# Autocorrelation attention, residual, layer normalisation and an expert-adapted linear layer

A Trainium2 kernel in raw Bass, and a series of changes to it. Each change is traced through the code, then its result is given.

The kernel cuts 8 batches of 512 positions by 2048 columns into 64 chunks of 256 columns and works through numbered windows, one chunk per window, with each engine running its own instruction stream. SP loads and stores, ScalarE normalises and moves spectra, GpSimd folds halves together, TensorE multiplies by the fold matrices into `ps`, and VectorE multiplies spectra, keeps the largest lags and forms their weights. Finished chunks go to the `parts` scratch in HBM; from window 9 on, tiles of 128 rows, loaded into `rows[w % 2]` a window ahead, get the attention part added, are normalised and are split into two F16 halves. Those halves feed the linear layer, whose adapted weight is prepared from window 1 on and whose products run from window `LAG` = 14. Every order between engines and DMAs is a counted semaphore, and the small buffers are reused in turn by chunk or window number.

## The inputs

The reference program's inputs, by name, type and shape:

~~~text
x: float32 [8, 512, 2048]
ctx_4096: float32 [8, 512, 2048]
L0_ffn_W: float32 [2048, 2048]
L0_ffn_bias: float32 [2048]
L0_ffn_A: float32 [16, 16, 2048]
L0_ffn_Bf: float32 [16, 2048, 16]
L0_ffn_coeffs: float32 [16]
L0_ffn_scales: float32 [16]
~~~

## The kernel

This version passes the check below. Parts that the changes do not touch are left out, as marked.

~~~python
from contextlib import ExitStack
import numpy as np
import concourse.bass as bass
from concourse import mybir
F32 = mybir.dt.float32
F16 = mybir.dt.float16
I32 = mybir.dt.int32
ALU = mybir.AluOpType
ACT = mybir.ActivationFunctionType
AX = mybir.AxisListType
T = 128
BATCH, L, D = 8, 512, 2048
TB = L // T
WC = 512
CH = 256
CHUNKS = D // CH
N = BATCH * CHUNKS
SUB = CH // T
XB, VB, LB = 3, 2, 5
LAG, KQ, WR = 14, 4, 3
UNFOLD_FROM = 8
PW, PREPARED = 4, 8
TOPK = int(2 * np.log(L))
KEPT2 = TOPK - 8
NEG = -3.0e38
EPS = 1e-5
ROWS = BATCH * L
TILES = ROWS // T
OT = D // T
DB = D // T
EXPERTS, RANK = 16, 16
ER = EXPERTS * RANK // T
W_SCALE = 2.0 ** 14
H_SCALE = 2.0 ** 10
LAG_SCALE = 2.0 ** 12
EXP_BITS = 0x7F800000
INV_BITS = 0x7F000000
ROOT_BITS = 0x5F3759DF
LINKS, TILE_LINKS, ROOT_LINKS = 12, 9, 14
def position_order():
    p = np.arange(T)
    return np.concatenate([p, 2 * T - 1 - p, 2 * T + p, L - 1 - p])
def lag_order():
    n = np.arange(1, T)
    return np.concatenate([[T], n, [0], 2 * T - n])
# ... lines 46 to 77 left out
def lags_of(weights):
    return weights.rearrange("p (h a l) -> p h a l", h=2, a=2)
def at_least(engine, sem, value):
    if isinstance(value, int) and value <= 0:
        return
    engine.wait_ge(sem, value)
def wait_apart(nc, engine, sem, value, cell):
    at_least(engine, sem, value)
    nc.vector.memset(cell, 0.0)
def inverse_root(nc, dve, veps, root, sq, out, gain, link, base):
    nc.vector.tensor_scalar(root.bitcast(I32), veps.bitcast(I32), -0.5, float(ROOT_BITS), ALU.mult, ALU.add
                            ).then_inc(link, 1)
    for i in range(3):
# ... lines 91 to 103 left out
        op.then_inc(link, 1)
def inverse_root_of_tile(nc, dve, veps, root, sq, out, gain, link, base):
    nc.vector.tensor_scalar(root.bitcast(I32), veps.bitcast(I32), -0.5, float(ROOT_BITS), ALU.mult, ALU.add
                            ).then_inc(link, 1)
# ... lines 108 to 120 left out
class Shared:
    def __init__(self, nc, ctx, x, values, consts):
        sb = lambda name, shape, dt=F32: ctx.enter_context(nc.sbuf_tensor(name, shape, dt))
        sem = lambda name: ctx.enter_context(nc.semaphore(name))
# ... lines 125 to 139 left out
    def load_x(self, sp, n):
        sp.dma_start(self.xs[n % XB][:, :, :], chunk_of(self.x, n)).then_inc(self.x_in[n % XB], 16)
    def load_v(self, sp, n):
        sp.dma_start(self.vs[n % VB][:, :, :], chunk_of(self.values, n)).then_inc(self.v_in[n % VB], 16)
        sp.dma_start(self.last[n % LB][:, :], last_row_of(self.values, n).partition_broadcast(T)
                     ).then_inc(self.last_in[n % LB], 16)
    def load_fold(self, sp):
        sp.dma_start(self.fold[:], self.consts["fold"]).then_inc(self.const_in[0], 16)
    def load_matrices(self, sp):
        for name, dst in (("inv", self.inv), ("lags", self.lags), ("ident16", self.ident16), ("out", self.outm)):
            sp.dma_start(dst[:], self.consts[name]).then_inc(self.const_in[1], 16)
def columns_of(n):
    return slice((n % CHUNKS) * CH, (n % CHUNKS + 1) * CH)
def chunk_of(dram, n):
    return dram[n // CHUNKS, :, columns_of(n)].rearrange("(k p) d -> p k d", p=T)
def parts_of(dram, n):
    return dram[n // CHUNKS, :, :, columns_of(n)].rearrange("k p d -> p k d")
def last_row_of(dram, n):
    return dram[n // CHUNKS, 3 * T, columns_of(n)]
def flow(nc, shared, x, W, A, Bf, coeffs, scales, parts, x1s, hrow, bias, whi, wlo, wscale, out):
# ... lines 160 to 164 left out
    with ExitStack() as ctx:
        sb = lambda name, shape, dt=F32: ctx.enter_context(nc.sbuf_tensor(name, shape, dt))
        sem = lambda name: ctx.enter_context(nc.semaphore(name))
# ... lines 168 to 175 left out
        with ExitStack() as early:
            pre = lambda name, shape, dt=F32: early.enter_context(nc.sbuf_tensor(name, shape, dt))
# ... lines 178 to 236 left out
        ps = ctx.enter_context(nc.psum_tensor("a_ps", [T, 4, 2, CH], F32))
        f_ps = ctx.enter_context(nc.psum_tensor("f_ps", [T, TB, WC], F32))
# ... lines 239 to 323 left out
        x_link = sem("p_x_link")
        w_in = [sem(f"f_w_in{i}") for i in range(WR)]
        w_read = sem("f_w_read")
        h_in = [sem(f"f_h_in{i}") for i in range(4)]
        h_out = sem("f_h_out")
        x1_out = sem("f_x1_out")
        attn_in = sem("f_attn_in")
        row_added = sem("f_row_added")
        bn_done = sem("f_bn_done")
        mv_done = sem("f_mv_done")
        f_var_done = sem("f_var_done")
        f_link = sem("f_link")
        f_gain_done = sem("f_gain_done")
        f_shift_done = sem("f_shift_done")
# ... lines 338 to 349 left out
        block = ctx.enter_context(nc.Block())
        def stats_tile(w):
            if 1 <= w <= 4:
                return w - 1
            if w >= 5 and (w - 5) % CHUNKS < 4 and (w - 5) // CHUNKS < BATCH - 2:
                return TB * ((w - 5) // CHUNKS + 1) + (w - 5) % CHUNKS
            return None
        def rows_job(w):
            return sum(stats_tile(i) is not None or row_tile(i) is not None for i in range(w % 2, w + 1, 2))
        def row_tile(w):
            if w >= 9 and (w - 9) % CHUNKS < 4 and (w - 9) // CHUNKS < BATCH:
                return TB * ((w - 9) // CHUNKS) + (w - 9) % CHUNKS
            return None
        def product_window(w):
            b, i = divmod(w - LAG, CHUNKS)
            return (b, i) if 0 <= b < BATCH else None
        def folded_once(n):
            return UNFOLD_FROM <= n < LAG
        def turned_by_dma(n):
            at = product_window(n)
            return n < N and at is not None
        def halved_odd(n):
            return turned_by_dma(n)
        def odd_joins(n):
            return SUB * sum(halved_odd(i) for i in range(n))
        def dma_turns(n):
            return sum(turned_by_dma(i) for i in range(n))
        def finished_group(w):
            at = product_window(w - 1)
            return 4 * at[0] + at[1] // 2 if at and at[1] % 2 else None
        @block.sync
        def _(sp):
            def load_x(n):
                if n < N:
                    at_least(sp, q_mm, 2 * (n - XB + 1))
                    shared.load_x(sp, n)
            def load_v(n):
                if n >= N:
                    return
                at_least(sp, v_mm, 2 * (n - VB + 1))
                at_least(sp, z_added, n - LB + 1)
                shared.load_v(sp, n)
            def load_rows(w):
                m, r = stats_tile(w), row_tile(w)
                if m is None and r is None:
                    return
                at_least(sp, rows_done, sum(stats_tile(i) is not None for i in range(w - 1)))
                at_least(sp, lo_done, sum(row_tile(i) is not None for i in range(w - 1)))
                at_least(sp, pw_summed, 2 * min(w - 2, PREPARED))
                source = r if m is None else m + TB
                sp.dma_start(rows[w % 2][:, :], x_rows[source * T:(source + 1) * T, :]).then_inc(rows_in[w % 2], 16)
            def load_attn(r, early):
                if r >= TILES:
                    return
                at_least(sp, row_added, r)
                if r == 0 and early:
                    sp.wait_ge(delta_mm, TB * OT)
                cols = slice(0, D) if r % TB else slice(0, D - CH) if early else slice(D - CH, D)
                sp.wait_ge(parts_out, 16 * (CHUNKS * (r // TB + 1) - (r % TB == 0 and early)))
                sp.dma_start(attn[:, cols], part_rows[r * T:(r + 1) * T, cols]).then_inc(attn_in, 16)
            def store_parts(n):
                sp.wait_ge(out_moved, n + 1)
                sp.dma_start(parts_of(parts, n), so[:, :, :]).then_inc(parts_out, 16)
            def turn_weights(n):
                at_least(sp, w0_mm, 2 * n)
                for part, written in enumerate((scaled, w_low)):
                    sp.wait_ge(written, SUB * (n + 1))
                    sp.dma_start_transpose(w_lag[:, part, :, :], w_row[:, part, :, :].rearrange("p g l -> p (g l)")
                                           ).then_inc(w_dma, 16)
            def store_x1(w, r):
                sp.wait_ge(row_added, r + 1)
                sp.dma_start(x1s[r * T:(r + 1) * T, :], rows[w % 2][:, :]).then_inc(x1_out, 16)
            def store_h(r):
                sp.wait_ge(hi_done, r + 1)
                sp.dma_start(hrow[0, r * T:(r + 1) * T, :], row_hi[:, :]).then_inc(h_out, 16)
                sp.wait_ge(lo_done, r + 1)
                sp.dma_start(hrow[1, r * T:(r + 1) * T, :], row_lo[:, :]).then_inc(h_out, 16)
            def unit_read(u):
# ... lines 428 to 430 left out
                if q == 3:
                    sp.wait_ge(product_mm, TB * (g + 1))
                else:
                    sp.wait_ge(w_read, 3 * g + q + 1)
            def load_weights(u):
# ... lines 436 to 442 left out
            def load_h(b, q):
                if b >= BATCH:
                    return
                unit_read(16 * (b - 1) + 12 + q)
                sp.wait_ge(h_out, 32 * TB * (b + 1))
                cols = slice(q * KQ * T, (q + 1) * KQ * T)
                for dst, part in ((h_hi, 0), (h_lo, 1)):
                    sp.dma_start_transpose(dst[q][:, :, :], hrow[part, b * L:(b + 1) * L, cols]).then_inc(h_in[q], 16)
            def load_group(g):
                if g >= 4 * BATCH:
                    return
                b, cols = g // 4, slice(g % 4 * WC, (g % 4 + 1) * WC)
                at_least(sp, y_done, TB * g)
                sp.dma_start(scale_sb[:, :], wscale[cols].partition_broadcast(T)).then_inc(scale_in, 16)
                at_least(sp, bias_added, g)
                sp.dma_start(bias_sb[:, :], bias[cols].partition_broadcast(T)).then_inc(bias_in, 16)
                at_least(sp, out_out, 16 * g)
                sp.wait_ge(x1_out, 16 * TB * (b + 1))
                sp.dma_start(x1p[:, :, :], x1s[b * L:(b + 1) * L, cols].rearrange("(i p) d -> p i d", p=T)
                             ).then_inc(x1p_in, 16)
            def store_group(g):
                b, cols = g // 4, slice(g % 4 * WC, (g % 4 + 1) * WC)
                if g == 4 * BATCH - 1:
                    for t in range(TB):
                        sp.wait_ge(y_added, TB * g + t + 1)
                        sp.dma_start(out[b, t * T:(t + 1) * T, cols], x1p[:, t, :]).then_inc(out_out, 16)
                    return
                sp.wait_ge(y_added, TB * (g + 1))
                sp.dma_start(out[b, :, cols].rearrange("(i p) d -> p i d", p=T), x1p[:, :, :]).then_inc(out_out, 16)
            def load_tile(n):
                if n >= OT:
# ... lines 474 to 481 left out
            def turn_high(n):
                sp.wait_ge(p_hi_done, n + 1)
                at_least(sp, p_hi_out, 16 * (n - 1))
                sp.dma_start_transpose(p_hi_t[n % 2][:, :, :], p_hi[n % 2][:, :]).then_inc(p_hi_turned, 16)
            def turn_low(n):
                sp.wait_ge(p_lo_done, n + 1)
                at_least(sp, p_lo_out, 16 * n)
                sp.dma_start_transpose(p_lo_t[:, :, :], p_lo[n % 2][:, :]).then_inc(p_lo_turned, 16)
            def tile_of(dram, n):
                return dram[:, n // TB, :, n % TB].rearrange("p q k o -> p q (k o)")
            def store_high(n):
                sp.wait_ge(p_hi_turned, 16 * (n + 1))
                sp.dma_start(tile_of(whi, n), p_hi_t[n % 2][:, :, :].rearrange("p (q k) o -> p q (k o)", k=KQ)
                             ).then_inc(p_hi_out, 16)
# ... lines 496 to 499 left out
            def load_first_rows(k, dst):
                sp.dma_start(dst, x_rows[k * T:(k + 1) * T, :]).then_inc(px_in[k], 16)
# ... lines 502 to 511 left out
            shared.load_x(sp, 1)
            sp.dma_start(b_in_sb, Bf.rearrange("e (p i) r -> p e (i r)", i=OT)).then_inc(b_in, 16)
            per = EXPERTS // ER
            for h in range(ER):
# ... lines 516 to 526 left out
            for w in range(windows + 1):
                r, g, at = row_tile(w), finished_group(w), product_window(w)
                made = 1 < w <= PREPARED + 1
                unit = 2 * (w - LAG)
                if 0 < w <= PREPARED:
                    load_rows(w + 1)
                load_x(w + 3)
                if r is not None and r % TB == 0:
                    load_attn(r, False)
                if made:
                    turn_high(2 * w - 4)
                if at:
                    load_weights(unit + 2)
                if at and at[1] == 0 and at[0] > 0:
                    for q in range(2, 4):
                        load_h(at[0], q)
                if g is not None:
                    store_group(g)
                    load_group(g + 1)
                if row_tile(w - 1) is not None:
                    store_h(row_tile(w - 1))
                if w > PREPARED:
                    load_rows(w + 1)
                if at and at[1] == 7:
                    for q in range(2):
                        load_h(at[0] + 1, q)
                if r is not None:
                    store_x1(w, r)
                    if r % TB < TB - 1:
                        load_attn(r + 1, True)
                if made:
                    store_high(2 * w - 4)
                    turn_low(2 * w - 4)
                    load_tile(2 * w - 4 + PW)
                    turn_high(2 * w - 3)
                    store_low(2 * w - 4)
                if w == LAG - 1:
                    sp.wait_ge(p_hi_out, 16 * OT)
                    sp.wait_ge(p_lo_out, 16 * OT)
                    sp.wait_ge(scale_out, 16 * OT)
                    load_weights(0)
                    load_weights(1)
# ... lines 569 to 583 left out
                if w == PREPARED + 2:
                    turn_low(OT - 1)
                    store_low(OT - 1)
                if PREPARED + 1 <= w < PREPARED + 1 + TB:
                    for n in range(TB * (w - PREPARED - 1), TB * (w - PREPARED)):
                        sp.dma_start(wscale[n * T:(n + 1) * T].unsqueeze(1), down[:, n:n + 1]).then_inc(scale_out, 16)
                if 1 <= w <= N:
                    store_parts(w - 1)
                if w >= CHUNKS and w % CHUNKS == 0 and w // CHUNKS <= BATCH:
                    load_attn(TB * (w // CHUNKS - 1), True)
            sp.wait_ge(out_out, 16 * (4 * BATCH - 1 + TB))
        @block.tensor
        def _(pe):
            def fold_matmul(pair, j, k, source):
                return nc.tensor.matmul(ps[:, pair, j, :], fold[:, k, :], source, start=True, stop=True)
            def fold_two(pair, j, terms):
                for i, (k, source) in enumerate(terms):
                    mm = nc.tensor.matmul(ps[:, pair, j, :], fold[:, k, :], source, start=(i == 0), stop=(i == 1))
                return mm
            def values(n):
                pe.wait_ge(v_folded, n + 1)
                at_least(pe, w0_used, 2 * (n - 1))
                if folded_once(n):
                    fold_two(2, 0, ((0, tv[:, 0, :]), (0, tv[:, 1, :])))
                    fold_two(2, 1, ((2, tv[:, 2, :]), (4, tv[:, 3, :]))).then_inc(v_mm, 1)
                    fold_two(3, 0, ((1, tv[:, 2, :]), (1, tv[:, 3, :])))
                    fold_two(3, 1, ((3, tv[:, 0, :]), (5, tv[:, 1, :]))).then_inc(v_mm, 1)
                    return
                v = vs[n % VB]
                fold_matmul(2, 0, 0, v[:, 0, :])
                fold_matmul(2, 1, 2, v[:, 3, :]).then_inc(v_mm, 1)
                fold_matmul(3, 0, 1, v[:, 1, :])
                fold_matmul(3, 1, 3, v[:, 2, :]).then_inc(v_mm, 1)
            def upper(n):
                pe.wait_ge(v_moved, n + 1)
                fold_matmul(2, 0, 0, tv[:, 1, :])
                fold_matmul(2, 1, 2, tv[:, 3, :]).then_inc(u_mm, 1)
                pe.wait_ge(v_patched, n + 1)
                fold_matmul(3, 0, 1, tv[:, 3, :])
                fold_matmul(3, 1, 3, tv[:, 1, :]).then_inc(u_mm, 1)
            def queries(n):
                pe.wait_ge(q_folded, n + 1)
# ... lines 626 to 736 left out
            def delta(n, j):
                at_least(pe, pw_added, TB * (n - 1) + j + 1)
                for h in range(ER):
                    mm = nc.tensor.matmul(f_ps[:, j, :], bt_sb[:, h, n * T:(n + 1) * T],
                                          a_sb[:, h, j * WC:(j + 1) * WC], start=(h == 0), stop=(h == ER - 1))
                mm.then_inc(delta_mm, 1)
            def fill(w, at, i):
                if i < 3 and 1 <= w <= PREPARED:
# ... lines 745 to 757 left out
            for w in range(windows):
# ... lines 759 to 783 left out
                fill(w, at, 6)
                if w < N and not turned_by_dma(w):
                    turn_weights(w)
                if w > 0:
# ... lines 788 to 791 left out
        def _(act):
            def copy(out, source, **how):
                return nc.scalar.activation(out, source, ACT.Copy, **how)
            def normalise(n):
                if n >= N:
                    return
                act.wait_ge(shared.x_in[n % XB], 16 * (n // XB + 1))
                at_least(act, stat_done, n // CHUNKS)
                gain = stat[:, n // CHUNKS % 2]
                for k in range(TB):
                    op = nc.scalar.activation(xs[n % XB][:, k, :], xs[n % XB][:, k, :], ACT.Identity,
                                              bias=gain[:, 1, k:k + 1], scale=gain[:, 0, k:k + 1])
                op.then_inc(q_normed, 1)
            def double_last(n):
# ... lines 806 to 810 left out
            def raise_upper(n):
                act.wait_ge(w1_used, 2 * (n + 1))
                copy(tu[0:1, 0, :], last[n % LB][0:1, :], scale=L * LAG_SCALE).then_inc(u_raised, 1)
            def raise_lower(n):
                act.wait_ge(w0_used, 2 * (n + 1))
                copy(tf[0:1, 0, :], last[n % LB][0:1, :], scale=L * LAG_SCALE).then_inc(f_raised, 1)
            def statistics(w):
# ... lines 818 to 827 left out
                nc.scalar.activation(row[:, :], row[:, :], ACT.Square, bias=minus_mean[:, k:k + 1],
                                     accum_out=squares[:, k:k + 1]).then_inc(rows_done, 1)
            def move_spectrum(n, dst, mm, moved, patched):
                act.wait_ge(mm, 2 * n + 1)
# ... lines 832 to 838 left out
            def move_values(n):
                at_least(act, w0_used, 2 * (n - 1))
                move_spectrum(n, vk[n % 2], v_mm, v_moved, v_patched)
            def move_upper(n):
                move_spectrum(n, uk[n % 2], u_mm, u_moved, u_patched)
# ... lines 844 to 887 left out
            def row_high(w, r):
                act.wait_ge(h_done, r + 1)
                at_least(act, h_out, 32 * r)
                copy(row_hi[:, :], rows[w % 2][:, :]).then_inc(hi_done, 1)
                if r < TB:
                    act.wait_ge(hi_done, r + 1)
                    at_least(act, lo_done, r)
                    copy(f_ps[:, :, :].rearrange("p a c -> p (a c)"), row_hi[:, :]).then_inc(hi_copied, 1)
            def tile_sums(w, n):
                act.wait_ge(pw_added, TB * (n + 1))
                at_least(act, pw_scale_known, n - 1)
                act.wait_ge(rows_done, w)
                at_least(act, pw_summed, n)
                nc.scalar.activation(rows[w % 2][:, :], w_sb[:, n % PW, :], ACT.Abs, accum_out=sums_w[n % 2][:, :]
# ... lines 902 to 964 left out
        def _(pool):
            def pairs(t):
                return t.rearrange("p (a j) c -> p j a c", j=2)
            def add(whole, part, op):
                return nc.gpsimd.tensor_tensor(whole, whole, part, op)
            def fold_values(n):
                if n >= N:
                    return
                v = vs[n % VB]
                pool.wait_ge(shared.v_in[n % VB], 16 * (n // VB + 1))
                at_least(pool, u_mm, 2 * n)
                by_half = pairs(v[:, :, :])
                nc.gpsimd.tensor_tensor(tv[:, 0:2, :], by_half[:, 0], by_half[:, 1], ALU.add).then_inc(v_paired, 1)
                pool.wait_ge(v_paired, n + 1)
                pool.wait_ge(doubled, n + 1)
                add(tv[:, 0:2, :], twice[:, :].unsqueeze(1).broadcast_to([T, 2, CH]), ALU.subtract
                    ).then_inc(v_lowered, 1)
                pool.wait_ge(v_lowered, n + 1)
                halved = nc.gpsimd.tensor_tensor(tv[:, 2:4, :], by_half[:, 0], by_half[:, 1], ALU.subtract)
                if folded_once(n):
                    halved.then_inc(v_folded, 1)
                    return
                halved.then_inc(v_halved, 1)
                pool.wait_ge(v_halved, n + 1 - sum(folded_once(i) for i in range(n)))
                by_half = pairs(tv[:, :, :])
                nc.gpsimd.tensor_tensor(v[:, 0:2, :], by_half[:, 0], by_half[:, 1], ALU.add)
                nc.gpsimd.tensor_tensor(v[:, 2:4, :], by_half[:, 0], by_half[:, 1], ALU.subtract
                                        ).then_inc(v_folded, 1)
            def fold_queries(n):
                if n >= N:
                    return
                q = xs[n % XB]
                pool.wait_ge(q_normed, n + 1)
                at_least(pool, q_folded, n)
                nc.gpsimd.tensor_tensor(tq[:, 0:2, :], q[:, 0:2, :], q[:, 2:4, :], ALU.add)
                nc.gpsimd.tensor_tensor(tq[:, 2:4, :], q[:, 0:2, :], q[:, 2:4, :], ALU.subtract
                                        ).then_inc(q_halved, 1)
                pool.wait_ge(q_halved, n + 1)
                by_half = pairs(tq[:, :, :])
                nc.gpsimd.tensor_tensor(q[:, 0:2, :], by_half[:, 0], by_half[:, 1], ALU.add)
                nc.gpsimd.tensor_tensor(q[:, 2:4, :], by_half[:, 0], by_half[:, 1], ALU.subtract
                                        ).then_inc(q_folded, 1)
            def add_products(n):
                pool.wait_ge(q_used, 2 * (n + 1))
                add(prod[:, 0:2, :], term[:, 0:2, :], ALU.add).then_inc(prod_added, 1)
                nc.gpsimd.tensor_tensor(prod[:, 2:4, :], term[:, 2:4, :], prod[:, 2:4, :], ALU.subtract
                                        ).then_inc(prod_added, 1)
            def add_upper(n):
                pool.wait_ge(w1_used, 2 * (n + 1))
                add(zu[:, 2:4, :], tu[:, 2:4, :], ALU.subtract)
                pool.wait_ge(u_raised, n + 1)
                add(zu[:, 0:2, :], tu[:, 0:2, :], ALU.add).then_inc(zu_added, 1)
            def add_lower(n):
                pool.wait_ge(w0_used, 2 * (n + 1))
                add(zv[:, 0:2, :], tw[:, 0:2, :], ALU.add)
                add(zv[:, 2:4, :], tw[:, 2:4, :], ALU.subtract).then_inc(z_paired, 1)
                add(zf[:, 2:4, :], tf[:, 2:4, :], ALU.subtract)
                pool.wait_ge(f_raised, n + 1)
                add(zf[:, 0:2, :], tf[:, 0:2, :], ALU.add)
                pool.wait_ge(z_paired, n + 1)
                pool.wait_ge(zu_added, n + 1)
                add(zu[:, 0:2, :], zv[:, 0:2, :], ALU.add)
                add(zu[:, 2:4, :], zv[:, 2:4, :], ALU.add).then_inc(z_added, 1)
            def add_row(w, r):
                pool.wait_ge(rows_in[w % 2], 16 * rows_job(w))
                pool.wait_ge(attn_in, 16 * (r + r // TB + 2))
                add(rows[w % 2][:, :], attn[:, :], ALU.add).then_inc(row_added, 1)
            def add_bias(g):
                pool.wait_ge(x1p_in, 16 * (g + 1))
                pool.wait_ge(bias_in, 16 * (g + 1))
                add(x1p[:, :, :], bias_sb[:, :].unsqueeze(1).broadcast_to([T, TB, WC]), ALU.add
                    ).then_inc(bias_added, 1)
            def add_group(g):
                pool.wait_ge(bias_added, g + 1)
                for t in range(TB):
                    pool.wait_ge(y_done, TB * g + t + 1)
                    add(x1p[:, t, :], y[:, t, :], ALU.add).then_inc(y_added, 1)
            nc.gpsimd.memset(rows_but_0[:, :], 1.0).then_inc(mask_set, 1)
            pool.wait_ge(mask_set, 1)
            nc.gpsimd.memset(rows_but_0[0:1, :], 0.0).then_inc(mask_set, 1)
            def tile_low(n):
                pool.wait_ge(p_hi_done, n + 1)
                at_least(pool, p_lo_turned, 16 * (n - 1))
                nc.gpsimd.tensor_tensor(p_lo[n % 2][:, :], w_sb[:, n % PW, :], p_hi[n % 2][:, :], ALU.subtract
# ... lines 1049 to 1077 left out
        def _(dve):
            def product(out, a, b):
                return nc.vector.tensor_tensor(out, a, b, ALU.mult)
            def twice_over(spectrum):
                return spectrum.rearrange("p j c -> p (j c)").unsqueeze(1).broadcast_to([T, 2, 2 * CH])
            def paired(blocks):
                return blocks.rearrange("p (a j) c -> p a (j c)", a=2)
            def four_over(spectrum):
                return spectrum.rearrange("p j c -> p (j c)").unsqueeze(1).unsqueeze(1).broadcast_to([T, 2, 2, 2 * CH])
            def both(blocks):
                return blocks.rearrange("p b (a j) c -> p b a (j c)", a=2)
# ... lines 1089 to 1098 left out
            def multiply_upper(n):
                u = uk[n % 2]
                at_least(dve, out_mm, 2 * n)
                dve.wait_ge(w1_mm, 2 * n + 1)
                dve.wait_ge(u_patched, n + 1)
                product(paired(zu[:, :, :]), twice_over(ps[:, 0, :, :]), paired(u[:, 0:4, :])).then_inc(w1_used, 1)
                dve.wait_ge(w1_mm, 2 * n + 2)
                product(paired(tu[:, :, :]), twice_over(ps[:, 1, :, :]), paired(u[:, 2:6, :])).then_inc(w1_used, 1)
# ... lines 1107 to 1126 left out
            def largest(n):
                for g in range(SUB):
                    wait_apart(nc, dve, corr_folded, SUB * n + g + 1, idle[:, 7 * g:7 * g + 1])
                    nc.vector.max(top_a[:, g, :], corr[:, g, :]).then_inc(top_a_found, 1)
                for g in range(SUB):
                    dve.wait_ge(top_a_found, SUB * n + g + 1)
                    nc.vector.tensor_scalar(minus_max[:, g:g + 1], top_a[:, g, 0:1], -1.0, None, ALU.mult
                                            ).then_inc(max_negated, 1)
            def choose(n):
                for g in range(SUB):
                    wait_apart(nc, dve, exp_done, SUB * n + g + 1, idle[:, 1 + g:2 + g])
                    nc.vector.match_replace(corr[:, g, :], top_a[:, g, :], corr[:, g, :], NEG).then_inc(first_marked, 1)
                for g in range(SUB):
                    wait_apart(nc, dve, first_marked, SUB * n + g + 1, idle[:, 3 + g:4 + g])
                    nc.vector.max(top_b[:, g, :], corr[:, g, :]).then_inc(top_b_found, 1)
                dve.wait_ge(top_b_found, SUB * (n + 1))
                nc.vector.memset(top_b[:, :, KEPT2:8], NEG).then_inc(top_b_cut, 1)
                wait_apart(nc, dve, top_b_cut, n + 1, idle[:, 5:6])
                for g in range(SUB):
                    nc.vector.match_replace(corr[:, g, :], top_b[:, g, :], corr[:, g, :], NEG).then_inc(all_marked, 1)
                for g in range(SUB):
                    dve.wait_ge(all_marked, SUB * n + g + 1)
                    nc.vector.scalar_tensor_tensor(out=corr[:, g, :], in0=corr[:, g, :], scalar=NEG, in1=wts[:, g, :],
                                                   op0=ALU.is_le, op1=ALU.mult, accum_out=total[:, g:g + 1]
                                                   ).then_inc(kept, 1)
                for g in range(SUB):
                    dve.wait_ge(kept, SUB * n + g + 1)
                    nc.vector.tensor_scalar(total[:, g:g + 1], total[:, g:g + 1], 1.0 / LAG_SCALE, None, ALU.mult
                                            ).then_inc(total_scaled, 1)
                for g in range(SUB):
                    dve.wait_ge(total_scaled, SUB * n + g + 1)
                    nc.vector.reciprocal(share[:, g:g + 1], total[:, g:g + 1]).then_inc(share_known, 1)
                for g in range(SUB):
                    dve.wait_ge(far_copied, SUB * n + g + 1)
                    by_lag, copied = lags_of(corr[:, g, :]), side[:, g, :].rearrange("p (h l) -> p h l", h=2)
                    near, far = by_lag[:, :, 0, 1:T], by_lag[:, :, 1, 1:T]
                    nc.vector.tensor_tensor(far, near, copied[:, :, 1:T], ALU.subtract)
                    nc.vector.tensor_tensor(near, near, copied[:, :, 1:T], ALU.add).then_inc(lags_folded, 1)
            def weights_low(n):
                for g in range(SUB):
                    dve.wait_ge(scaled, SUB * n + g + 1)
                    dve.wait_ge(lags_folded, SUB * n + g + 1)
                    nc.vector.scalar_tensor_tensor(out=w_row[:, 1, g, :], in0=corr[:, g, :], scalar=share[:, g:g + 1],
                                                   in1=w_row[:, 0, g, :], op0=ALU.mult, op1=ALU.subtract
                                                   ).then_inc(w_low, 1)
            def close_statistics(w):
                m = stats_tile(w - 1)
                if m is None or m % TB < TB - 1:
                    return
                of = m // TB + 1
                gain, columns = stat[:, of % 2, :, :], slice((m - TB + 1) % (2 * TB), m % (2 * TB) + 1)
                dve.wait_ge(rows_done, m + 1)
                dve.wait_ge(q_normed, CHUNKS * (of - 1))
                link, base = root_link, ROOT_LINKS * (of - 1)
                nc.vector.scalar_tensor_tensor(out=s_veps[:, :], in0=squares[:, columns], scalar=1.0 / D, in1=eps4[:, :],
                                               op0=ALU.mult, op1=ALU.add).then_inc(link, 1)
                dve.wait_ge(link, base + 1)
                nc.vector.scalar_tensor_tensor(out=s_root[:, :].bitcast(I32), in0=s_veps[:, :].bitcast(I32), scalar=-0.5,
                                               in1=bits4[:, :], op0=ALU.mult, op1=ALU.add).then_inc(link, 1)
                for i in range(3):
                    at = base + 4 * i
                    dve.wait_ge(link, at + 2)
                    nc.vector.tensor_tensor(s_sq[:, :], s_root[:, :], s_veps[:, :], ALU.mult).then_inc(link, 1)
                    dve.wait_ge(link, at + 3)
                    nc.vector.tensor_tensor(s_sq[:, :], s_sq[:, :], s_root[:, :], ALU.mult).then_inc(link, 1)
                    dve.wait_ge(link, at + 4)
                    nc.vector.scalar_tensor_tensor(out=s_sq[:, :], in0=s_sq[:, :], scalar=-0.5, in1=three_halves[:, :],
                                                   op0=ALU.mult, op1=ALU.add).then_inc(link, 1)
                    dve.wait_ge(link, at + 5)
                    nc.vector.tensor_tensor(gain[:, 0, :] if i == 2 else s_root[:, :], s_root[:, :], s_sq[:, :], ALU.mult
                                            ).then_inc(link, 1)
                dve.wait_ge(link, base + ROOT_LINKS)
                nc.vector.tensor_tensor(gain[:, 1, :], minus_mean[:, columns], gain[:, 0, :], ALU.mult
                                        ).then_inc(stat_done, 1)
            def part_output(n):
                dve.wait_ge(out_copied, n + 1)
                at_least(dve, parts_out, 16 * n)
                by_sign = so[:, :, :].rearrange("p (j s) c -> p s j c", s=2)
                even, odd = ps[:, 2:4, 0, :], skew[:, :, :]
                nc.vector.tensor_tensor(by_sign[:, 0], even, odd, ALU.add)
                nc.vector.tensor_tensor(by_sign[:, 1], even, odd, ALU.subtract).then_inc(out_moved, 1)
            def row_statistics(w, r):
                dve.wait_ge(row_added, r + 1)
                for j in range(4):
                    op = nc.vector.bn_stats(f_bn[:, j, :], rows[w % 2][:, j * WC:(j + 1) * WC])
                op.then_inc(bn_done, 1)
                wait_apart(nc, dve, bn_done, r + 1, idle[:, 6:7])
                nc.vector.bn_aggr(f_mv[:, :], f_bn[:, :, :].rearrange("p a s -> p (a s)")).then_inc(mv_done, 1)
                dve.wait_ge(mv_done, r + 1)
                nc.vector.tensor_scalar(f_veps[:, :], f_mv[:, 1:2], EPS, None, ALU.add).then_inc(f_var_done, 1)
            def row_gain(r):
                dve.wait_ge(f_var_done, r + 1)
# ... lines 1219 to 1223 left out
            def row_low(w, r):
# ... lines 1225 to 1227 left out
                if r < TB:
                    dve.wait_ge(hi_copied, r + 1)
                    high = f_ps[:, :, :].rearrange("p a c -> p (a c)")
                nc.vector.tensor_tensor(row_lo[:, :], rows[w % 2][:, :], high, ALU.subtract).then_inc(lo_done, 1)
            def scale_group(g):
                dve.wait_ge(scale_in, 16 * (g + 1))
# ... lines 1234 to 1237 left out
            def first_statistics(k, source):
                dve.wait_ge(px_in[k], 16)
                for j in range(4):
                    op = nc.vector.bn_stats(x_bn[k][:, j, :], source[:, j * WC:(j + 1) * WC])
                op.then_inc(x_bn_done, 1)
            def first_gain():
# ... lines 1244 to 1248 left out
                veps, sq = f_ps[:, 0, 0:TB], f_ps[:, 1, 0:TB]
                nc.vector.tensor_scalar(veps, x_mv[:, :, 1], EPS, None, ALU.add).then_inc(x_var_done, 1)
                dve.wait_ge(x_var_done, 1)
                inverse_root(nc, dve, veps, root[:, :], sq, stat[:, 0, 0, :], 1.0, x_link, 0
                             ).then_inc(x_link, 1)
                dve.wait_ge(x_link, LINKS + 1)
                nc.vector.scalar_tensor_tensor(out=stat[:, 0, 1, :], in0=x_mv[:, :, 0], scalar=-1.0,
                                               in1=stat[:, 0, 0, :], op0=ALU.mult, op1=ALU.mult).then_inc(x_link, 1)
            def weigh(h):
                dve.wait_ge(b_turned, h + 1)
                by_row = bt_sb[:, h, :].rearrange("e (p i) -> e i p", i=OT)
                nc.vector.tensor_scalar(by_row, f_ps[:, :, :].rearrange("p a (i o) -> p (a i) o", o=T), mix[:, h:h + 1],
                                        None, ALU.mult).then_inc(b_weighted, 1)
            def tile_add(n, j):
                if j == 0:
                    dve.wait_ge(pw_in[n % PW], 16 * (n // PW + 1))
                dve.wait_ge(delta_mm, TB * n + j + 1)
                part = w_sb[:, n % PW, j * WC:(j + 1) * WC]
                nc.vector.tensor_tensor(part, part, f_ps[:, j, :], ALU.add).then_inc(pw_added, 1)
            def tile_scale(n):
                total_w = sums_w[n % 2]
                dve.wait_ge(pw_summed, n + 1)
                nc.vector.tensor_scalar(total_w[:, :], total_w[:, :], 2.0 ** -100, None, ALU.max).then_inc(pw_link, 1)
                dve.wait_ge(pw_link, 3 * n + 1)
                nc.vector.tensor_scalar(floor2[:, :].bitcast(I32), total_w[:, :].bitcast(I32), EXP_BITS, None,
                                        ALU.bitwise_and).then_inc(pw_link, 1)
                dve.wait_ge(pw_link, 3 * n + 2)
                nc.vector.tensor_scalar(inverse2[:, :].bitcast(I32), floor2[:, :].bitcast(I32), -1.0,
                                        float(INV_BITS), ALU.mult, ALU.add).then_inc(pw_link, 1)
                dve.wait_ge(pw_link, 3 * n + 3)
                at_least(dve, pw_scaled, n - 1)
                nc.vector.tensor_scalar(down[:, n:n + 1], floor2[:, :], 1.0 / (W_SCALE * H_SCALE), None, ALU.mult)
                nc.vector.tensor_scalar(up[n % 2][:, :], inverse2[:, :], W_SCALE, None, ALU.mult
                                        ).then_inc(pw_scale_known, 1)
            nc.vector.memset(eps4[:, :], EPS)
            nc.vector.memset(three_halves[:, :], 1.5)
            nc.vector.memset(bits4[:, :], ROOT_BITS)
            dve.wait_ge(table_loaded, 1)
            for k, source in enumerate((rows[0][:, :], rows[1][:, :], w_sb[:, 0, :], w_sb[:, 1, :])):
                first_statistics(k, source)
            first_gain()
            for w in range(windows + 1):
                r, g = row_tile(w), finished_group(w)
                if g is not None:
                    scale_group(g)
                if w < N:
                    multiply_queries(w)
                if 0 < w <= PREPARED:
                    tile_add(2 * w - 2, 0)
                if 1 <= w <= N:
                    multiply_upper(w - 1)
                if 1 < w <= PREPARED + 1:
                    tile_scale(2 * w - 3)
                close_statistics(w)
                if 0 < w <= PREPARED:
                    tile_add(2 * w - 2, 1)
                if 1 <= w <= N:
                    multiply_lower(w - 1)
                if row_tile(w - 1) is not None:
                    row_low(w - 1, row_tile(w - 1))
                if 0 < w <= PREPARED:
# ... lines 1310 to 1315 left out
                    weigh(0)
                if w < N:
                    part_corr(w)
                    largest(w)
                    choose(w)
                    weights_low(w)
                if w == 0:
                    weigh(1)
                if 0 < w <= PREPARED:
                    tile_scale(2 * w - 2)
                    for j in range(TB - 1):
                        tile_add(2 * w - 1, j)
                if r is not None:
                    row_statistics(w, r)
                if 1 <= w <= N:
                    part_output(w - 1)
                if r is not None:
                    row_gain(r)
                if 0 < w <= PREPARED:
                    tile_add(2 * w - 1, TB - 1)
def program(nc, x, values, W, bias, A, Bf, coeffs, scales, consts, out):
    parts = nc.dram_tensor("parts_scratch", [BATCH, 4, T, D], F32, kind="Internal").ap()
    x1s = nc.dram_tensor("x1_scratch", [ROWS, D], F32, kind="Internal").ap()
    hrow = nc.dram_tensor("h_scratch", [2, ROWS, D], F16, kind="Internal").ap()
    whi = nc.dram_tensor("whi_scratch", [T, D // WC, DB // KQ, TB, KQ, T], F16, kind="Internal").ap()
    wlo = nc.dram_tensor("wlo_scratch", [T, D // WC, DB // KQ, TB, KQ, T], F16, kind="Internal").ap()
    wscale = nc.dram_tensor("wscale_scratch", [D], F32, kind="Internal").ap()
# ... lines 1343 to 1345 left out
_INS = ["x", "ctx_4096", "L0_ffn_W", "L0_ffn_bias", "L0_ffn_A", "L0_ffn_Bf", "L0_ffn_coeffs", "L0_ffn_scales"]
def kernel(**inputs):
# ... lines 1348 to 1351 left out
    for name in _INS:
# ... lines 1353 to 1357 left out
        args.append(nc.dram_tensor(f"in_{name}_dram", a.shape, mybir.dt.from_np(a.dtype), kind="ExternalInput").ap())
    for name, a in transform_matrices().items():
        a = np.ascontiguousarray(a if a.dtype == np.float16 else a.astype(np.float32))
        arrays[f"const_{name}_dram"] = a
        consts[name] = nc.dram_tensor(f"const_{name}_dram", a.shape, mybir.dt.from_np(a.dtype), kind="ExternalInput").ap()
    out = nc.dram_tensor("out_0_dram", (BATCH, L, D), F32, kind="ExternalOutput").ap()
# ... lines 1364 to 1367 left out
~~~

## The check

Each version is built for the chip and then run in the instruction-level simulator with its race detector on. The run must end, and the outputs must be finite and agree with the reference within bounds. A version can fail by a data race (a PSUM bank conflict among them), a semaphore race, a deadlock, NaN or inf, wrong values, a read of memory that it has not written, or a refusal by the build. The simulator fills memory that was never written with NaN and refuses most reads of bytes that still belong to an earlier tile.

## Change 1, to the kernel above

~~~diff
--- before.py
+++ after.py
@@ -327,7 +327,6 @@
         h_in = [sem(f"f_h_in{i}") for i in range(4)]
         h_out = sem("f_h_out")
         x1_out = sem("f_x1_out")
-        attn_in = sem("f_attn_in")
         row_added = sem("f_row_added")
         bn_done = sem("f_bn_done")
         mv_done = sem("f_mv_done")
@@ -398,15 +397,6 @@
                 at_least(sp, pw_summed, 2 * min(w - 2, PREPARED))
                 source = r if m is None else m + TB
                 sp.dma_start(rows[w % 2][:, :], x_rows[source * T:(source + 1) * T, :]).then_inc(rows_in[w % 2], 16)
-            def load_attn(r, early):
-                if r >= TILES:
-                    return
-                at_least(sp, row_added, r)
-                if r == 0 and early:
-                    sp.wait_ge(delta_mm, TB * OT)
-                cols = slice(0, D) if r % TB else slice(0, D - CH) if early else slice(D - CH, D)
-                sp.wait_ge(parts_out, 16 * (CHUNKS * (r // TB + 1) - (r % TB == 0 and early)))
-                sp.dma_start(attn[:, cols], part_rows[r * T:(r + 1) * T, cols]).then_inc(attn_in, 16)
             def store_parts(n):
                 sp.wait_ge(out_moved, n + 1)
                 sp.dma_start(parts_of(parts, n), so[:, :, :]).then_inc(parts_out, 16)
@@ -417,7 +407,7 @@
                     sp.dma_start_transpose(w_lag[:, part, :, :], w_row[:, part, :, :].rearrange("p g l -> p (g l)")
                                            ).then_inc(w_dma, 16)
             def store_x1(w, r):
-                sp.wait_ge(row_added, r + 1)
+                sp.wait_ge(row_added, 16 * (r + 1))
                 sp.dma_start(x1s[r * T:(r + 1) * T, :], rows[w % 2][:, :]).then_inc(x1_out, 16)
             def store_h(r):
                 sp.wait_ge(hi_done, r + 1)
@@ -531,8 +521,6 @@
                 if 0 < w <= PREPARED:
                     load_rows(w + 1)
                 load_x(w + 3)
-                if r is not None and r % TB == 0:
-                    load_attn(r, False)
                 if made:
                     turn_high(2 * w - 4)
                 if at:
@@ -552,8 +540,6 @@
                         load_h(at[0] + 1, q)
                 if r is not None:
                     store_x1(w, r)
-                    if r % TB < TB - 1:
-                        load_attn(r + 1, True)
                 if made:
                     store_high(2 * w - 4)
                     turn_low(2 * w - 4)
@@ -589,8 +575,6 @@
                         sp.dma_start(wscale[n * T:(n + 1) * T].unsqueeze(1), down[:, n:n + 1]).then_inc(scale_out, 16)
                 if 1 <= w <= N:
                     store_parts(w - 1)
-                if w >= CHUNKS and w % CHUNKS == 0 and w // CHUNKS <= BATCH:
-                    load_attn(TB * (w // CHUNKS - 1), True)
             sp.wait_ge(out_out, 16 * (4 * BATCH - 1 + TB))
         @block.tensor
         def _(pe):
@@ -1027,8 +1011,9 @@
                 add(zu[:, 2:4, :], zv[:, 2:4, :], ALU.add).then_inc(z_added, 1)
             def add_row(w, r):
                 pool.wait_ge(rows_in[w % 2], 16 * rows_job(w))
-                pool.wait_ge(attn_in, 16 * (r + r // TB + 2))
-                add(rows[w % 2][:, :], attn[:, :], ALU.add).then_inc(row_added, 1)
+                pool.wait_ge(parts_out, 16 * CHUNKS * (r // TB + 1))
+                nc.gpsimd.dma_start(rows[w % 2][:, :], part_rows[r * T:(r + 1) * T, :], accum_op=ALU.add
+                                    ).then_inc(row_added, 16)
             def add_bias(g):
                 pool.wait_ge(x1p_in, 16 * (g + 1))
                 pool.wait_ge(bias_in, 16 * (g + 1))
@@ -1206,7 +1191,7 @@
                 nc.vector.tensor_tensor(by_sign[:, 0], even, odd, ALU.add)
                 nc.vector.tensor_tensor(by_sign[:, 1], even, odd, ALU.subtract).then_inc(out_moved, 1)
             def row_statistics(w, r):
-                dve.wait_ge(row_added, r + 1)
+                dve.wait_ge(row_added, 16 * (r + 1))
                 for j in range(4):
                     op = nc.vector.bn_stats(f_bn[:, j, :], rows[w % 2][:, j * WC:(j + 1) * WC])
                 op.then_inc(bn_done, 1)
~~~

Instead of loading `attn` and adding it on GpSimd, `add_row` now issues an accumulating DMA from `part_rows` into `rows[w % 2]`, which raises `row_added` by 16. Two things are to be checked: whether `row_added` at `16 * (r + 1)` implies that tile `r`'s own DMA has fully landed, and whether `rows_in` and `parts_out` order both operands before that DMA.

Each tile's DMA in `add_row` carries `.then_inc(row_added, 16)`, and `store_x1(w, r)` on SP waits for `16 * (r + 1)`. The Trainium skill (DMA: Bandwidth & Descriptors) states that the 16 arrive as single increments from engines that finish independently, so two DMAs in flight on one semaphore fill each other's count. Tile r + 1's DMA awaits `rows_in` and `parts_out`. Inside a batch its row comes from `load_rows(w + 1)`, which SP issues in window w before `store_x1(w, r)` and which awaits `lo_done` only through tile r - 1. The `parts_out` count is equal for all four tiles of a batch.

Neither wait stands behind SP's wait for tile r. Where GpSimd has no other wait between the two DMAs, as can happen once the 64 chunks are done, fifteen increments of tile r and one of tile r + 1 can meet it, and `store_x1` then saves a row still lacking attention values, on a chip too.

`rows_in` at `16 * rows_job(w)` orders the loaded row. `part_output(n)` awaits `parts_out` at 16n, so the stores land one by one. Both operands are ordered; the semaphore race on `row_added` remains.

Verdict: it fails with a semaphore race.

Result: the version failed with a semaphore race.

~~~text
SemaphoreRace: Pool (I-20950) increments semaphore 215:f_row_added from 480 to 496 and is not ordered after SP (I-2089)'s wait for it >= 480, which can be met by Pool (I-20947) (incremented it to 480) and also by this update: on hardware the wait may pass after either.
~~~

## Change 2, to the kernel above

~~~diff
--- before.py
+++ after.py
@@ -354,6 +354,10 @@
             if w >= 5 and (w - 5) % CHUNKS < 4 and (w - 5) // CHUNKS < BATCH - 2:
                 return TB * ((w - 5) // CHUNKS + 1) + (w - 5) % CHUNKS
             return None
+        def closed_batch(w):
+            if w == 5:
+                return 1
+            return (w - 13) // CHUNKS + 2 if w >= 13 and (w - 13) % CHUNKS == 0 and (w - 13) // CHUNKS < BATCH - 2 else None
         def rows_job(w):
             return sum(stats_tile(i) is not None or row_tile(i) is not None for i in range(w % 2, w + 1, 2))
         def row_tile(w):
@@ -603,12 +607,6 @@
             def values(n):
                 pe.wait_ge(v_folded, n + 1)
                 at_least(pe, w0_used, 2 * (n - 1))
-                if folded_once(n):
-                    fold_two(2, 0, ((0, tv[:, 0, :]), (0, tv[:, 1, :])))
-                    fold_two(2, 1, ((2, tv[:, 2, :]), (4, tv[:, 3, :]))).then_inc(v_mm, 1)
-                    fold_two(3, 0, ((1, tv[:, 2, :]), (1, tv[:, 3, :])))
-                    fold_two(3, 1, ((3, tv[:, 0, :]), (5, tv[:, 1, :]))).then_inc(v_mm, 1)
-                    return
                 v = vs[n % VB]
                 fold_matmul(2, 0, 0, v[:, 0, :])
                 fold_matmul(2, 1, 2, v[:, 3, :]).then_inc(v_mm, 1)
@@ -796,7 +794,7 @@
                 if n >= N:
                     return
                 act.wait_ge(shared.x_in[n % XB], 16 * (n // XB + 1))
-                at_least(act, stat_done, n // CHUNKS)
+                at_least(act, stat_done, TB * (n // CHUNKS))
                 gain = stat[:, n // CHUNKS % 2]
                 for k in range(TB):
                     op = nc.scalar.activation(xs[n % XB][:, k, :], xs[n % XB][:, k, :], ACT.Identity,
@@ -1170,12 +1168,12 @@
                                                    in1=w_row[:, 0, g, :], op0=ALU.mult, op1=ALU.subtract
                                                    ).then_inc(w_low, 1)
             def close_statistics(w):
-                m = stats_tile(w - 1)
-                if m is None or m % TB < TB - 1:
-                    return
-                of = m // TB + 1
-                gain, columns = stat[:, of % 2, :, :], slice((m - TB + 1) % (2 * TB), m % (2 * TB) + 1)
-                dve.wait_ge(rows_done, m + 1)
+                of = closed_batch(w)
+                if of is None:
+                    return
+                first = TB * (of - 1) % (2 * TB)
+                gain, columns = stat[:, of % 2, :, :], slice(first, first + TB)
+                dve.wait_ge(rows_done, TB * of)
                 dve.wait_ge(q_normed, CHUNKS * (of - 1))
                 link, base = root_link, ROOT_LINKS * (of - 1)
                 nc.vector.scalar_tensor_tensor(out=s_veps[:, :], in0=squares[:, columns], scalar=1.0 / D, in1=eps4[:, :],
@@ -1299,7 +1297,6 @@
                     multiply_upper(w - 1)
                 if 1 < w <= PREPARED + 1:
                     tile_scale(2 * w - 3)
-                close_statistics(w)
                 if 0 < w <= PREPARED:
                     tile_add(2 * w - 2, 1)
                 if 1 <= w <= N:
@@ -1319,6 +1316,7 @@
                     largest(w)
                     choose(w)
                     weights_low(w)
+                close_statistics(w)
                 if w == 0:
                     weigh(1)
                 if 0 < w <= PREPARED:
~~~

`close_statistics` moves later through `closed_batch`, `values` always multiplies from `vs`, and `normalise` waits for `TB * (n // CHUNKS)` on `stat_done`. Two things are to be checked: whether `fold_values` leaves twice-folded data in `vs[n % VB]` for every chunk that `values` reads, and whether the increments of `stat_done` reach the count `normalise` awaits.

`folded_once(n)` holds for chunks 8 to 13. For them `fold_values` returns after `halved.then_inc(v_folded, 1)`, with the single fold in `tv` and `vs[n % VB]` as loaded. `values` now feeds that buffer to `fold_matmul`, so six chunks would get the spectrum of unfolded values. That fault gives wrong numbers, which are compared only once a run has ended.

`close_statistics` raises `stat_done` by 1 per batch, on its last instruction; the steps before it raise `root_link`. `normalise(8)` waits for `TB * (8 // CHUNKS)`, which is 4. Batch 1 closes with `q_normed` at 0, batch 2 awaits 8, and batch 3 awaits 16.

Chunks 0 to 7 bring `q_normed` to 8, so `stat_done` cannot pass 2. The third closing needs the `q_normed` increments of chunks 8 to 15, and each of those chunks waits in `normalise` for a `stat_done` of 4 or more. The Trainium skill (TensorE: Matmul & The Clock Gate) calls ScalarE's queue strict FIFO, so everything behind `normalise(8)` stands too. The circle is closed and the run deadlocks.

Verdict: it deadlocks.

Result: the version deadlocked.

~~~text
DeadlockException: Deadlock detected!
simulate(): machine quiescent with 57 timeline(s) still parked — deadlock:
  core 0 I-14492: parked on SemWait { wait: SyncWait { sync_type: semaphore, id: 172, ant_name: Some("a_stat_done"), wait_mode: sem_ge_imm, wait_value: Some(4), wait_reg: None }, receive_overhead_ns: 8 }
  core 0 I-14493: parked on DeviceAcquire { device: Engine { engine: Activation, component: WAIT_STAGE }, role: OTHER, parts: DeviceParts { mask: 65535, mode: 0 } }
  core 0 I-14494: parked on DeviceAcquire { device: Engine { engine: Activation, component: WAIT_STAGE }, role: OTHER, parts: DeviceParts { mask: 65535, mode: 0 } }
  core 0 I-14495: parked on DeviceAcquire { device: Engine { engine: Activation, component: WAIT_STAGE }, role: OTHER, parts: DeviceParts { mask: 65535, mode: 0 } }
[cut]
~~~

## Change 3, to the kernel above

~~~diff
--- before.py
+++ after.py
@@ -327,8 +327,7 @@
         h_in = [sem(f"f_h_in{i}") for i in range(4)]
         h_out = sem("f_h_out")
         x1_out = sem("f_x1_out")
-        attn_in = sem("f_attn_in")
-        row_added = sem("f_row_added")
+        row_added = [sem(f"f_row_added{i}") for i in range(2)]
         bn_done = sem("f_bn_done")
         mv_done = sem("f_mv_done")
         f_var_done = sem("f_var_done")
@@ -398,15 +397,6 @@
                 at_least(sp, pw_summed, 2 * min(w - 2, PREPARED))
                 source = r if m is None else m + TB
                 sp.dma_start(rows[w % 2][:, :], x_rows[source * T:(source + 1) * T, :]).then_inc(rows_in[w % 2], 16)
-            def load_attn(r, early):
-                if r >= TILES:
-                    return
-                at_least(sp, row_added, r)
-                if r == 0 and early:
-                    sp.wait_ge(delta_mm, TB * OT)
-                cols = slice(0, D) if r % TB else slice(0, D - CH) if early else slice(D - CH, D)
-                sp.wait_ge(parts_out, 16 * (CHUNKS * (r // TB + 1) - (r % TB == 0 and early)))
-                sp.dma_start(attn[:, cols], part_rows[r * T:(r + 1) * T, cols]).then_inc(attn_in, 16)
             def store_parts(n):
                 sp.wait_ge(out_moved, n + 1)
                 sp.dma_start(parts_of(parts, n), so[:, :, :]).then_inc(parts_out, 16)
@@ -417,7 +407,7 @@
                     sp.dma_start_transpose(w_lag[:, part, :, :], w_row[:, part, :, :].rearrange("p g l -> p (g l)")
                                            ).then_inc(w_dma, 16)
             def store_x1(w, r):
-                sp.wait_ge(row_added, r + 1)
+                sp.wait_ge(row_added[w % 2], 16 * (r // 2 + 1))
                 sp.dma_start(x1s[r * T:(r + 1) * T, :], rows[w % 2][:, :]).then_inc(x1_out, 16)
             def store_h(r):
                 sp.wait_ge(hi_done, r + 1)
@@ -531,8 +521,6 @@
                 if 0 < w <= PREPARED:
                     load_rows(w + 1)
                 load_x(w + 3)
-                if r is not None and r % TB == 0:
-                    load_attn(r, False)
                 if made:
                     turn_high(2 * w - 4)
                 if at:
@@ -552,8 +540,6 @@
                         load_h(at[0] + 1, q)
                 if r is not None:
                     store_x1(w, r)
-                    if r % TB < TB - 1:
-                        load_attn(r + 1, True)
                 if made:
                     store_high(2 * w - 4)
                     turn_low(2 * w - 4)
@@ -589,8 +575,6 @@
                         sp.dma_start(wscale[n * T:(n + 1) * T].unsqueeze(1), down[:, n:n + 1]).then_inc(scale_out, 16)
                 if 1 <= w <= N:
                     store_parts(w - 1)
-                if w >= CHUNKS and w % CHUNKS == 0 and w // CHUNKS <= BATCH:
-                    load_attn(TB * (w // CHUNKS - 1), True)
             sp.wait_ge(out_out, 16 * (4 * BATCH - 1 + TB))
         @block.tensor
         def _(pe):
@@ -1027,8 +1011,9 @@
                 add(zu[:, 2:4, :], zv[:, 2:4, :], ALU.add).then_inc(z_added, 1)
             def add_row(w, r):
                 pool.wait_ge(rows_in[w % 2], 16 * rows_job(w))
-                pool.wait_ge(attn_in, 16 * (r + r // TB + 2))
-                add(rows[w % 2][:, :], attn[:, :], ALU.add).then_inc(row_added, 1)
+                pool.wait_ge(parts_out, 16 * CHUNKS * (r // TB + 1))
+                nc.gpsimd.dma_start(rows[w % 2][:, :], part_rows[r * T:(r + 1) * T, :], accum_op=ALU.add
+                                    ).then_inc(row_added[w % 2], 16)
             def add_bias(g):
                 pool.wait_ge(x1p_in, 16 * (g + 1))
                 pool.wait_ge(bias_in, 16 * (g + 1))
@@ -1206,7 +1191,7 @@
                 nc.vector.tensor_tensor(by_sign[:, 0], even, odd, ALU.add)
                 nc.vector.tensor_tensor(by_sign[:, 1], even, odd, ALU.subtract).then_inc(out_moved, 1)
             def row_statistics(w, r):
-                dve.wait_ge(row_added, r + 1)
+                dve.wait_ge(row_added[w % 2], 16 * (r // 2 + 1))
                 for j in range(4):
                     op = nc.vector.bn_stats(f_bn[:, j, :], rows[w % 2][:, j * WC:(j + 1) * WC])
                 op.then_inc(bn_done, 1)
~~~

The `attn` load and GpSimd add become an accumulating DMA into `rows[w % 2]`, counted on one of two `row_added` semaphores. Two things are to be checked: whether `16 * (r // 2 + 1)` on `row_added[w % 2]` is reached only when tile `r`'s DMA has landed, and whether `rows_in` and `parts_out` order the loaded row and the stored parts before that DMA.

`row_tile` places tile r at window 9 + 8 * (r // 4) + r % 4, so tiles alternate between the two semaphores: tile 0 waits for 16 on one, tile 1 for 16 on the other, tile 2 for 32 on the first. The next DMA on tile r's semaphore belongs to tile r + 2 and awaits its own row load. Inside a batch that load is `load_rows(w + 2)`, which SP issues in window w + 1, after `store_x1(w, r)` has passed its wait. It also awaits `lo_done` through tile r, raised by `row_low`, which follows `row_statistics(w, r)` on VectorE. Across batches the gap is wider. Both waits pass before further increments, so the count means tile r alone has landed.

`pool.wait_ge(rows_in[w % 2], 16 * rows_job(w))` covers the row load. Each batch has eight stores, and `part_output(n)` awaits `parts_out` at 16n, so a count of 128 * (r // 4 + 1) means all have landed. The removed attention load awaited that same full count, so no new dependency arises. Accumulation issued from GpSimd is the form the Trainium skill (DMA: Bandwidth & Descriptors) requires.

Verdict: it passes the check.

Result: the version passed the check.
